# A change to a kernel

A Trainium2 kernel in raw Bass. Each change is traced through the code before it is run; then its result is given, and at the end why.

## The inputs

The reference program's inputs, by name, type and shape:

~~~text
L0_attn_x: float32 [32, 256, 128]
L0_attn_Wkqv: float32 [16, 128, 264]
L0_attn_bkqv: float32 [16, 264]
L0_attn_Wp: float32 [128, 128]
L0_attn_bp: float32 [128]
L0_ffn_gate_w: float32 [16, 128]
L0_ffn_e_bias: float32 [16]
L0_ffn_gate_proj: float32 [16, 64, 128]
L0_ffn_up_proj: float32 [16, 64, 128]
L0_ffn_down_proj: float32 [16, 128, 64]
L0_ffn_shared_gate_w: float32 [64, 128]
L0_ffn_shared_up_w: float32 [64, 128]
L0_ffn_shared_down_w: float32 [128, 64]
L1_attn_wq: float32 [128, 128]
L1_attn_wk: float32 [128, 128]
L1_attn_wv: float32 [128, 128]
L1_attn_wo: float32 [128, 128]
L1_ffn_w1: float32 [128, 512]
L1_ffn_b1: float32 [512]
L1_ffn_w2: float32 [512, 128]
L1_ffn_b2: float32 [128]
~~~

## The kernel

This version passes the check below. Parts that the changes do not touch are left out, as marked.

~~~python
from contextlib import ExitStack
import concourse.bass as bass
from concourse import mybir
ALU = mybir.AluOpType
ACT = mybir.ActivationFunctionType
F32 = mybir.dt.float32
BF16 = mybir.dt.bfloat16
F32R = mybir.dt.float32r
AX_X = mybir.AxisListType.X
P = 128
H = 16
DH = P // H
N = 256
TB = N // P
VW = DH + 1
LN_EPS = 1e-5
E = 16
INTER = 64
NG = 4
EG = E // NG
TOP_K = 4
TOPK_GROUP = 2
SCALING = 2.5
PAIRS = E // 2
BLOCKS = PAIRS + 1
CHUNK = 512
TC = CHUNK // P
WIDTH = 512
WB = WIDTH // P
PARTS = 3
BIG = 1e15
TINY = 1e-15
DEN_MIN = 1e-6
C_IDENT, C_MASK, C_ZSUM, C_LAST, C_SEL, C_WIDTH = 0, P, 2 * P, 3 * P, 4 * P, 4 * P + PAIRS * P
R_BP, R_EB, R_B2, R_WIDTH = 0, P, P + E, 2 * P + E
ROWS = 32
def after(engine, semaphore, count):
    if isinstance(count, int) and count <= 0:
        return
    engine.wait_ge(semaphore, count)
def pe_split_product(nc, out, hi, lo, other_hi, other_lo, stop):
    nc.tensor.matmul(out, hi, other_hi, start=True, stop=False)
    nc.tensor.matmul(out, hi, other_lo, start=False, stop=False)
    return nc.tensor.matmul(out, lo, other_hi, start=False, stop=stop)
class Names:
    def __init__(self, nc, stack):
        self.nc, self.stack = nc, stack
    def sb(self, name, shape, dt=F32):
        return self.stack.enter_context(self.nc.sbuf_tensor(name, shape, dt))
    def ps(self, name, shape, dt=F32):
        return self.stack.enter_context(self.nc.psum_tensor(name, shape, dt))
    def sem(self, name):
        return self.stack.enter_context(self.nc.semaphore(name))
def load_and_fold(nc, io, keep, tiles):
    with ExitStack() as stack:
        m = Names(nc, stack)
        consts = m.sb("consts_sb", [P, C_WIDTH])
# ... lines 58 to 90 left out
        for rows, pair in ((gate_rows, keep.gateT), (up_rows, keep.upT)):
# ... lines 92 to 94 left out
        down = down_cols[:, 0:E, :].rearrange("p (j e) i -> p j (e i)", e=2)
# ... lines 96 to 108 left out
        with nc.Block() as block:
            @block.sync
            def _(sp):
                sp.dma_start(keep.ident, io["consts"][:, C_IDENT:C_IDENT + P]).then_inc(consts_in, 16)
                sp.dma_start(consts[:, :], io["consts"]).then_inc(consts_in, 16)
# ... lines 114 to 145 left out
            def _(pool):
                nc.gpsimd.memset(ones_row[:, :], 1.0).then_inc(ones_set, 1)
                for part in keep.gateT + keep.upT:
                    nc.gpsimd.memset(part[:, PAIRS, INTER:P].bitcast(F32), 0.0).then_inc(ones_set, 1)
                nc.gpsimd.memset(keep.downT[:, PAIRS, :], 0.0).then_inc(ones_set, 1)
            @block.tensor
            def _(pe):
# ... lines 153 to 155 left out
                for n, (parts, cols, items, dst) in enumerate(jobs):
# ... lines 157 to 161 left out
                    for at, (c, lhsT, rhs) in enumerate(items):
                        if rhs is None:
                            rows = lhsT.shape[0]
                            last = nc.tensor.transpose(bank[i][0:parts, c], lhsT, keep.ident[0:rows, 0:rows])
                        else:
                            more = at > 0 and items[at - 1][0] == c
                            last = nc.tensor.matmul(bank[i][0:parts, c], lhsT, rhs, start=not more,
                                                    stop=at + 1 == len(items) or items[at + 1][0] != c)
                    last.then_inc(bank_full[i], 1)
            @block.vector
            def _(dve):
# ... lines 173 to 179 stand in the diff
                    dve.wait_ge(bank_full[i], count_at[i][n])
                    src = bank[i][0:parts, 0:cols]
                    scale = float(P) ** -0.5
                    if isinstance(dst, tuple):
                        hi, lo = dst
                        src = src.rearrange("p (a b) -> p a b", a=hi.shape[1])
                        scale = scale if n >= folds_from else 1.0
                        split += 1
                        dve.wait_ge(rounded, split)
                        ins = nc.vector.scalar_tensor_tensor(out=lo, in0=src, scalar=scale, in1=hi, op0=ALU.mult,
                                                             op1=ALU.subtract)
                    else:
# ... lines 192 to 195 left out
                        ins = nc.vector.tensor_copy(dst, src)
                    ins.then_inc(bank_read[i], 1)
# ... lines 198 to 202 left out
            def _(act):
# ... lines 204 to 212 left out
def rstd_of_all(nc, keep, tiles, name):
    with ExitStack() as stack:
        m = Names(nc, stack)
        std, eps = m.sb(f"std_{name}", [P, tiles]), m.sb(f"eps_{name}", [P, 1])
        eps_set, var_done, std_done = m.sem(f"eps_set_{name}"), m.sem(f"var_done_{name}"), m.sem(f"std_done_{name}")
        inverted = m.sem(f"inverted_{name}")
        with nc.Block() as block:
            @block.scalar
            def _(act):
                act.wait_ge(eps_set, 1)
                act.wait_ge(var_done, tiles)
                nc.scalar.activation(std[:, :], keep.mv[:, :, 1], ACT.Sqrt, bias=eps[:, 0:1]).then_inc(std_done, 1)
            @block.vector
            def _(dve):
                nc.vector.memset(eps[:, :], LN_EPS).then_inc(eps_set, 1)
                for t in range(tiles):
                    nc.vector.bn_aggr(keep.mv[:, t, :], keep.stats[:, t, :]).then_inc(var_done, 1)
                dve.wait_ge(std_done, 1)
                nc.vector.reciprocal(keep.rstd[:, :], std[:, :]).then_inc(inverted, 1)
                dve.wait_ge(inverted, 1)
                nc.vector.scalar_tensor_tensor(out=keep.shift[:, :], in0=keep.mv[:, :, 0], scalar=-1.0,
                                               in1=keep.rstd[:, :], op0=ALU.mult, op1=ALU.mult)
def causal_attention(nc, keep, batches):
    pairs = batches // 2
    PT = 2 * TB
# ... lines 238 to 246 left out
    with ExitStack() as stack:
        m = Names(nc, stack)
        xh = m.sb("xh0", [P, PT, P])
        xTs = m.sb("xTs0", [P, W2])
        ones = m.sb("ones0", [P, 4])
        x_hi = m.sb("x_hi", [P, 2, W2], F32R)
        x_lo = m.sb("x_lo", [P, 2, W2], F32R)
# ... lines 254 to 268 left out
        misc = m.ps("misc0", [P, 512])
        set_up, cleared = m.sem("set_up"), m.sem("cleared")
        xh_done, xh_turned, xTs_done = m.sem("xh_done"), m.sem("xh_turned"), m.sem("xTs_done")
        x_rounded, x_split, bp_added = m.sem("x_rounded"), m.sem("x_split"), m.sem("bp_added")
        v_ready, v_done = m.sem("v_ready"), m.sem("v_done")
        g_ready, g_taken, g_rounded, g_split = m.sem("g_ready"), m.sem("g_taken"), m.sem("g_rounded"), m.sem("g_split")
# ... lines 275 to 277 left out
        attn_turned, attnT_done, proj_ready, res_done = m.sem("attn_turned"), m.sem("attnT_done"), m.sem("proj_ready"), m.sem("res_done")
# ... lines 279 to 289 left out
        def pe_turn_x(pe, p):
            pe.wait_ge(xh_done, (p + 1) * PT)
            after(pe, res_done, p - 1)
            for t in range(PT):
                last = nc.tensor.transpose(misc[:, t * P:(t + 1) * P], xh[:, t, :], keep.ident)
            last.then_inc(xh_turned, 1)
# ... lines 296 to 369 left out
        def act_xT(act, p):
            act.wait_ge(xh_turned, p + 1)
            after(act, v_ready, p)
            after(act, x_split, p)
            nc.scalar.copy(xTs[:, :], misc[:, :]).then_inc(xTs_done, 1)
# ... lines 375 to 455 left out
        def dve_residual(dve, p):
            dve.wait_ge(proj_ready, p + 1)
            dve.wait_ge(bp_added, p + 1)
            xs = keep.x[:, bass.ds(p * PT, PT), :]
            nc.vector.tensor_tensor(xs, misc[:, :].rearrange("p (t d) -> p t d", t=PT), xs, ALU.add
                                    ).then_inc(res_done, 1)
        def dve_stats(dve, p):
            dve.wait_ge(res_done, p + 1)
            for t in range(PT):
                nc.vector.bn_stats(keep.stats[:, p * PT + t, :], keep.x[:, p * PT + t, :])
# ... lines 466 to 477 left out
        with nc.Block() as block:
            @block.tensor
            def _(pe):
# ... lines 481 to 518 left out
            def _(act):
# ... lines 520 to 539 left out
            def _(pool):
                nc.gpsimd.memset(xh[:, :, P - 1:P], 1.0).then_inc(set_up, 1)
# ... lines 542 to 561 left out
            def _(dve):
                dve_norm(dve, 0)
                def body(p, i, first, last):
                    for s in range(SLOTS):
# ... lines 566 to 572 left out
                        if not first:
# ... lines 574 to 577 left out
                            if s == PROJECT_AT + 1:
                                dve_stats(dve, p - 1)
# ... lines 580 to 583 left out
                    dve_turned(dve, END, s)
                dve_copy_o(dve, END, GROUPS - 1)
                for t in range(PT):
                    dve_normalise(dve, END, t)
                dve_residual(dve, END)
                dve_stats(dve, END)
def over_pairs(engine, pairs, body):
    body(0, True)
    if pairs > 1:
        body(1, False)
# ... lines 594 to 738 stand in the diff
        gated = m.sb("gated", [P, 2, CHUNK])
        inter = m.sb("inter", [P, 2, CHUNK])
# ... lines 741 to 790 stand in the diff
                                             x_hi[:, i, :], x_lo[:, i, :], True).then_inc(u_ready, 1)
# ... lines 792 to 864 stand in the diff
                                                        ALU.mult).then_inc(gated_done, 1)
                                dve.wait_ge(gated_done, c * PAIRS + j + 1)
                                dve.wait_ge(w_ready, c * PAIRS + j + 1)
                                nc.vector.tensor_tensor(inter[:, q, :], w_ps[q][:, :], gated[:, q, :],
                                                        ALU.mult).then_inc(inter_done, 1)
# ... lines 870 to 883 stand in the diff
    HP = H // 2
    PITCH = 64
    DROWS = 3 * DH + 4
    IROW, IROWS = 32, 6
    NORM_Q, NORM_K = 3 * DH, 3 * DH + 2
    W2 = 2 * N
    SPARE = 6
    RING = 12
    TURN = 3
    PRODUCTS = (0, 1, 2, 3)
# ... lines 894 to 897 left out
    with ExitStack() as stack:
        m = Names(nc, stack)
        xh = m.sb("xh3", [P, TB, P])
        xTs = m.sb("xTs3", [P, N])
# ... lines 902 to 918 left out
        misc = m.ps("misc3", [P, 512])
# ... lines 920 to 924 left out
        S_ = m.sem
        zeroed, v_cleared = S_("zeroed"), S_("v_cleared")
        xh_done, xh_turned, xT_done, qkv_ready = S_("xh_done3"), S_("xh_turned3"), S_("xT_done3"), S_("qkv_ready")
# ... lines 928 to 935 left out
        attn_turned, attnT_done, proj_ready, res_done = S_("attn_turned3"), S_("attnT_done3"), S_("proj_ready3"), S_("res_done3")
# ... lines 937 to 944 left out
        def pe_turn_x(pe, b):
            pe.wait_ge(xh_done, (b + 1) * TB)
            after(pe, res_done, b - 3)
            after(pe, hi_done, b * TB)
            after(pe, qkv_taken, b * TB)
            for j in range(TB):
                last = nc.tensor.transpose(misc[:, j * P:(j + 1) * P], xh[:, j, :], keep.ident)
            last.then_inc(xh_turned, 1)
        def pe_qkv(pe, b, j):
            pe.wait_ge(xT_done, b + 1)
# ... lines 955 to 958 left out
        def pe_turn_rows(pe, b, p):
# ... lines 960 to 962 left out
            for side in range(2):
                for j in range(TB):
                    at = (side * TB + j) * P
# ... lines 966 to 968 left out
        def pe_pairs(pe, b, p, i):
# ... lines 970 to 972 left out
            for j in range(TB):
                for ps, r0, n in ((d_ps, 0, DROWS), (i_ps, IROW, IROWS)):
                    for e in range(2):
                        at = slice(e * PITCH + r0, e * PITCH + r0 + n)
# ... lines 977 to 981 left out
        def pe_values(pe, b, g, i):
# ... lines 983 to 987 left out
            for j in range(TB):
                for q in range(GROUP):
                    out = o_ps[q * ROWS:(q + 1) * ROWS, (g % 2) * N:(g % 2 + 1) * N]
                    at = q % 2 * W2 + j * N
# ... lines 992 to 1014 left out
        def act_norm(act, b):
            after(act, xh_turned, b)
            for j in range(TB):
                t = b * TB + j
                nc.scalar.activation(xh[:, j, :], keep.x[:, t, :], ACT.Identity, bias=keep.shift_col(t),
                                     scale=keep.rstd_col(t)).then_inc(xh_done, 1)
        def act_xT(act, b):
            act.wait_ge(xh_turned, b + 1)
            after(act, qkv_ready, b * TB)
            nc.scalar.copy(xTs[:, :], misc[:, 0:N]).then_inc(xT_done, 1)
# ... lines 1025 to 1151 left out
        def dve_residual(dve, b):
            dve.wait_ge(proj_ready, b + 1)
            xs = keep.x[:, bass.ds(b * TB, TB), :]
            nc.vector.tensor_tensor(xs, misc[:, N:2 * N].rearrange("p (t d) -> p t d", t=TB), xs, ALU.add
                                    ).then_inc(res_done, 1)
        def dve_stats(dve, b):
            dve.wait_ge(res_done, b + 1)
            for j in range(TB):
                nc.vector.bn_stats(keep.stats[:, b * TB + j, :], keep.x[:, b * TB + j, :])
# ... lines 1161 to 1270 left out
                def body(b, i, one_before, two_before, three_before, one_after, two_after):
                    for p in PRODUCTS:
                        pool_product(pool, b, p, i)
                    for p in range(HP):
                        pool_sum(pool, b, p, i)
# ... lines 1276 to 1324 left out
def mlp(nc, io, keep, y_dram, tiles):
    pairs = tiles // (2 * TC)
    chunks = 2 * pairs
    with ExitStack() as stack:
        m = Names(nc, stack)
        xh = m.sb("xh4", [P, 2, TC, P])
        xTs = m.sb("xTs4", [P, 2, CHUNK])
# ... lines 1332 to 1335 left out
        x_ps = m.ps("x_ps4", [P, 512])
        h_ps = [m.ps(f"h_ps{i}", [P, 512]) for i in range(4)]
        y_ps = [m.ps(f"y_ps4{i}", [P, 512]) for i in range(2)]
        xh_done, xh_turned, xT_done = m.sem("xh_done4"), m.sem("xh_turned4"), m.sem("xT_done4")
# ... lines 1340 to 1343 left out
        with nc.Block() as block:
            @block.tensor
            def _(pe):
                def turn(c, i):
# ... lines 1348 to 1351 left out
                    last.then_inc(xh_turned, 1)
                def up(c, i, first):
                    pe.wait_ge(xT_done, c + 1)
# ... lines 1355 to 1359 left out
                def down(c, i):
# ... lines 1361 to 1369 left out
                def body(p, first):
                    for i in range(2):
                        c = 2 * p + i
                        turn(c, i)
                        if not (first and i == 0):
                            down(c - 1, 1 - i)
                        up(c, i, first)
# ... lines 1377 to 1379 left out
            def _(act):
                def body(p, first):
                    for i in range(2):
                        c = 2 * p + i
                        act.wait_ge(xh_turned, c + 1)
                        if not first:
                            act.wait_ge(h_ready, (c - 1) * WB)
                        nc.scalar.copy(xTs[:, i, :], x_ps[:, :]).then_inc(xT_done, 1)
                        for w in range(WB):
# ... lines 1389 to 1391 left out
                            nc.scalar.activation(hidden[:, i, w, :], h_ps[w][:, :], ACT.Relu,
                                                 bias=keep.b1T[:, w:w + 1]).then_inc(relu_done, 1)
                over_pairs(act, pairs, body)
            @block.vector
            def _(dve):
                b2 = keep.biases[:, R_B2:R_B2 + P].unsqueeze(1).to_broadcast([P, TC, P])
                def norm(c, i):
                    after(dve, xh_turned, c - 1)
                    for t in range(TC):
                        n = c * TC + t
                        nc.vector.tensor_scalar(xh[:, i, t, :], keep.x[:, n, :], keep.mv[:, n, 0:1],
                                                keep.rstd_col(n), ALU.subtract, ALU.mult).then_inc(xh_done, 1)
                def finish(p, i, first):
# ... lines 1405 to 1407 left out
                    nc.vector.tensor_tensor(y[:, i, :, :], keep.x[:, bass.ds(c * TC, TC), :], b2,
                                            ALU.add).then_inc(bias_added, 1)
                    dve.wait_ge(bias_added, c + 1)
                    dve.wait_ge(y_ready, c + 1)
                    nc.vector.tensor_tensor(y[:, i, :, :], y_ps[i][:, :].rearrange("p (t d) -> p t d", t=TC),
                                            y[:, i, :, :], ALU.add).then_inc(y_done, 1)
                def body(p, first):
                    norm(2 * p, 0)
                    if not first:
                        finish(p - 1, 1, False)
                    norm(2 * p + 1, 1)
                    finish(p, 0, first)
# ... lines 1420 to 1422 left out
            def _(sp):
# ... lines 1424 to 1426 left out
                def body(p, first):
                    for i in range(2):
                        c = 2 * p + i
                        sp.wait_ge(y_done, c + 1)
                        sp.dma_start(dram[:, bass.ds(c * TC, TC), :], y[:, i, :, :]).then_inc(stored[i], 16)
                over_pairs(sp, pairs, body)
                for i in range(2):
                    sp.wait_ge(stored[i], 16 * pairs)
class Kept:
    def __init__(self, m, tiles):
        self.x = m.sb("x", [P, tiles, P])
        self.mv = m.sb("mv", [P, tiles, 2])
        self.rstd = m.sb("rstd", [P, tiles])
        self.shift = m.sb("shift", [P, tiles])
        self.stats = m.sb("stats", [P, tiles, 6])
        self.ident_f = m.sb("ident", [P, P])
        self.ident = self.ident_f[:, :]
        self.ident_bf = m.sb("ident_bf", [P, P], BF16)
        self.biases = m.sb("biases", [P, R_WIDTH])
        self.qkvoT = m.sb("qkvoT", [P, 4, P])
# ... lines 1447 to 1453 stand in the diff
        self.wp = m.sb("wp", [P, P])
        self.gateT = tuple(m.sb(f"gateT_{part}", [P, BLOCKS, P], F32R) for part in ("hi", "lo"))
        self.upT = tuple(m.sb(f"upT_{part}", [P, BLOCKS, P], F32R) for part in ("hi", "lo"))
        self.downT = m.sb("downT", [P, BLOCKS, P])
        self.routerT = m.sb("routerT", [P, E])
    def shift_col(self, t):
# ... lines 1460 to 1469 stand in the diff
        keep = Kept(Names(nc, stack), tiles)
        with ExitStack() as first:
            keep.first_block(Names(nc, first))
            load_and_fold(nc, io, keep, tiles)
            rstd_of_all(nc, keep, tiles, "attn")
# ... lines 1475 to 1484 stand in the diff
        if stop >= 4:
            rstd_of_all(nc, keep, tiles, "mlp")
            mlp(nc, io, keep, out, tiles)
            return
        stored = stack.enter_context(nc.semaphore("stored"))
        with nc.Block() as block:
            @block.sync
            def _(sp):
                y = out.rearrange("b (j p) d -> p (b j) d", p=P)
                sp.dma_start(y, keep.x[:, :, :]).then_inc(stored, 16)
                sp.wait_ge(stored, 16)
def constants():
    import numpy as np
    c = np.zeros((P, C_WIDTH), np.float32)
# ... lines 1499 to 1504 left out
    for part in range(PARTS):
# ... lines 1506 to 1528 left out
~~~

## The check

Each version is built for the chip and then run in the instruction-level simulator with its race detector on. The run must end, and the outputs must be finite and agree with the reference within bounds. A version can fail by a data race, a semaphore race, a deadlock, NaN or inf, wrong values, a read of memory that it has not written, or a refusal by the build. The simulator fills memory that was never written with NaN and refuses most reads of bytes that still belong to an earlier tile.

## Change 1, to the kernel above

~~~diff
--- before.py
+++ after.py
@@ -173,7 +173,7 @@
                 dve.wait_ge(consts_in, 32)
                 nc.vector.tensor_copy(keep.ident_bf[:, :], keep.ident)
                 nc.vector.tensor_copy(keep.mask_bf[:, :], consts[:, C_MASK:C_MASK + P])
-                nc.vector.tensor_copy(keep.sel_bf[:, :], consts[0:PARTS * E, C_SEL:C_WIDTH])
+                nc.vector.tensor_copy(keep.sel[:, :], consts[0:2 * E, C_SEL:C_WIDTH])
                 split = 0
                 for n, (parts, cols, items, dst) in enumerate(jobs):
                     i = n % 4
@@ -594,145 +594,41 @@
     if pairs > 2:
         with engine.Fori(2, pairs) as p:
             body(p, False)
-def route(nc, keep, wide, tiles):
+def over_pairs_ahead(engine, pairs, body):
+    body(0, True, pairs > 1)
+    if pairs > 2:
+        with engine.Fori(1, pairs - 1) as p:
+            body(p, False, True)
+    if pairs > 1:
+        body(pairs - 1, False, False)
+def moe(nc, keep, tiles):
     pairs = tiles // (2 * TC)
+    chunks = 2 * pairs
+    T2 = 2 * TC
+    PARTS_OF_ROUTE = 11
+    TAKEN = (0, 4, 16, 23, 29, 35, 41, 47, 53, 59, 62, 68)
+    STEPS = TAKEN[-1]
+    TURN_AT, LOGITS_AT, WEIGHTS_AT = (1, 3), (2, 4), 6
+    SCORE_AT, SPLIT_AT, ROUTE_AT = 5, (2, 14), 6
     with ExitStack() as stack:
         m = Names(nc, stack)
         xh = m.sb("xh1", [P, 2, TC, P])
         xTs = m.sb("xTs1", [P, 2, CHUNK])
-        logits = m.sb("logits", [P, tiles, E])
-        score = m.sb("score", [P, tiles, E])
-        choice = m.sb("choice", [P, tiles, E])
-        rank = m.sb("rank", [P, tiles, E])
-        test = m.sb("test", [P, tiles, E])
-        hi2 = m.sb("hi2", [P, tiles, NG, 2])
-        sum2 = m.sb("sum2", [P, tiles, NG, 2])
-        gscore = m.sb("gscore", [P, tiles, NG])
-        grank = m.sb("grank", [P, tiles, NG])
-        gtest = m.sb("gtest", [P, tiles, NG])
-        total = m.sb("total", [P, tiles])
-        inv = m.sb("inv", [P, tiles])
-        x_ps = [m.ps(f"x_ps{i}", [P, 512]) for i in range(2)]
-        l_ps = [m.ps(f"l_ps{i}", [P, 512]) for i in range(2)]
-        xh_done, xh_turned = m.sem("xh_done1"), m.sem("xh_turned1")
-        xTs_done, xT_done = m.sem("xTs_done1"), m.sem("xT_done1")
-        l_ready, l_copied = m.sem("l_ready"), m.sem("l_copied")
-        scored, step = m.sem("scored"), m.sem("route_step")
-        with nc.Block() as block:
-            @block.tensor
-            def _(pe):
-                def body(p, first):
-                    for i in range(2):
-                        c = 2 * p + i
-                        pe.wait_ge(xh_done, (c + 1) * TC)
-                        if not first:
-                            pe.wait_ge(xTs_done, c - 1)
-                            pe.wait_ge(xT_done, c - 1)
-                        for t in range(TC):
-                            last = nc.tensor.transpose(x_ps[i][:, t * P:(t + 1) * P], xh[:, i, t, :], keep.ident)
-                        last.then_inc(xh_turned, 1)
-                        pe.wait_ge(xTs_done, c + 1)
-                        if not first:
-                            pe.wait_ge(l_copied, c - 1)
-                        for t in range(TC):
-                            last = nc.tensor.matmul(l_ps[i][:, t * E:(t + 1) * E], xTs[:, i, t * P:(t + 1) * P],
-                                                    keep.routerT[:, :], start=True, stop=True)
-                        last.then_inc(l_ready, 1)
-                over_pairs(pe, pairs, body)
-            @block.scalar
-            def _(act):
-                def body(p, first):
-                    for i in range(2):
-                        c = 2 * p + i
-                        act.wait_ge(xh_turned, c + 1)
-                        if not first:
-                            act.wait_ge(l_ready, c - 1)
-                        nc.scalar.copy(xTs[:, i, :], x_ps[i][:, :]).then_inc(xTs_done, 1)
-                        act.wait_ge(xTs_done, c + 1)
-                        nc.scalar.copy(wide.xT[:, c, :], xTs[:, i, :]).then_inc(xT_done, 1)
-                over_pairs(act, pairs, body)
-                act.wait_ge(l_copied, 2 * pairs)
-                nc.scalar.activation(score[:, :, :], logits[:, :, :], ACT.Sigmoid).then_inc(scored, 1)
-            @block.vector
-            def _(dve):
-                def norm(c, i):
-                    for t in range(TC):
-                        n = c * TC + t
-                        nc.vector.tensor_scalar(xh[:, i, t, :], keep.x[:, n, :], keep.mv[:, n, 0:1],
-                                                keep.rstd_col(n), ALU.subtract, ALU.mult).then_inc(xh_done, 1)
-                def body(p, first):
-                    for i in range(2):
-                        c = 2 * p + i
-                        if not first:
-                            dve.wait_ge(xh_turned, c - 1)
-                        norm(c, i)
-                    for i in range(2):
-                        c = 2 * p + i
-                        dve.wait_ge(l_ready, c + 1)
-                        nc.vector.tensor_copy(logits[:, bass.ds(c * TC, TC), :],
-                                              l_ps[i][:, 0:TC * E].rearrange("p (t e) -> p t e", t=TC)
-                                              ).then_inc(l_copied, 1)
-                over_pairs(dve, pairs, body)
-                steps = [0]
-                def then(ins):
-                    steps[0] += 1
-                    ins.then_inc(step, 1)
-                    dve.wait_ge(step, steps[0])
-                v = nc.vector
-                dve.wait_ge(scored, 1)
-                bias = keep.biases[:, R_EB:R_EB + E].unsqueeze(1).to_broadcast([P, tiles, E])
-                then(v.tensor_tensor(choice[:, :, :], score[:, :, :], bias, ALU.add))
-                quad = choice[:, :, :].rearrange("p t (g h a) -> p t g h a", g=NG, h=2)
-                flat = lambda ap: ap.rearrange("p t g h -> p (t g h)")
-                half = choice[:, :, :].rearrange("p t (q a) -> p (t q) a", a=2)
-                hi2f, sum2f = flat(hi2[:, :, :, :]), flat(sum2[:, :, :, :])
-                v.tensor_tensor(hi2f, half[:, :, 0], half[:, :, 1], ALU.max)
-                then(v.tensor_tensor(sum2f, half[:, :, 0], half[:, :, 1], ALU.add))
-                hi2p = hi2[:, :, :, :].rearrange("p t g h -> p (t g) h")
-                sum2p = sum2[:, :, :, :].rearrange("p t g h -> p (t g) h")
-                gs = gscore[:, :, :].rearrange("p t g -> p (t g)")
-                gt = gtest[:, :, :].rearrange("p t g -> p (t g)")
-                v.tensor_tensor(gs, hi2p[:, :, 0], hi2p[:, :, 1], ALU.add)
-                then(v.tensor_tensor(gt, sum2p[:, :, 0], sum2p[:, :, 1], ALU.max))
-                then(v.tensor_tensor(gs, gs, gt, ALU.max))
-                def ranks(values, rank, test, width):
-                    for e in range(width):
-                        ins = v.memset(rank[:, :, e:e + 1], float(width - 1 - e))
-                    then(ins)
-                    for d in range(1, width):
-                        lo, hi = slice(0, width - d), slice(d, width)
-                        then(v.tensor_tensor(test[:, :, lo], values[:, :, lo], values[:, :, hi], ALU.is_ge))
-                        then(v.tensor_tensor(rank[:, :, lo], rank[:, :, lo], test[:, :, lo], ALU.subtract))
-                        then(v.tensor_tensor(rank[:, :, hi], rank[:, :, hi], test[:, :, lo], ALU.add))
-                ranks(gscore, grank, gtest, NG)
-                then(v.tensor_scalar(gtest[:, :, :], grank[:, :, :], float(TOPK_GROUP), None, ALU.is_lt))
-                grouped = choice[:, :, :].rearrange("p t (g a) -> p (t g) a", g=NG)
-                then(v.tensor_tensor(grouped, grouped,
-                                     gtest[:, :, :].rearrange("p t g -> p (t g)").unsqueeze(2)
-                                     .to_broadcast([P, tiles * NG, EG]), ALU.mult))
-                ranks(choice, rank, test, E)
-                then(v.scalar_tensor_tensor(out=test[:, :, :], in0=rank[:, :, :], scalar=float(TOP_K),
-                                            in1=score[:, :, :], op0=ALU.is_lt, op1=ALU.mult))
-                then(v.tensor_reduce(total[:, :], test[:, :, :], AX_X, ALU.add))
-                then(v.tensor_scalar(total[:, :], total[:, :], 1e-20, None, ALU.add))
-                then(v.reciprocal(inv[:, :], total[:, :]))
-                then(v.scalar_tensor_tensor(out=rank[:, :, :], in0=test[:, :, :], scalar=SCALING,
-                                            in1=inv[:, :].unsqueeze(2).to_broadcast([P, tiles, E]),
-                                            op0=ALU.mult, op1=ALU.mult))
-                v.memset(wide.weight[:, tiles:tiles + TC, :], 0.0)
-                v.memset(wide.xT[:, tiles // TC, :], 0.0)
-                for part in range(PARTS):
-                    w = wide.weight[:, 0:tiles, part * E:(part + 1) * E]
-                    then(v.tensor_copy(w, rank[:, :, :]))
-                    if part < PARTS - 1:
-                        then(v.tensor_tensor(rank[:, :, :], rank[:, :, :], w, ALU.subtract))
-def experts(nc, keep, wide, tiles):
-    pairs = tiles // (2 * TC)
-    chunks = 2 * pairs
-    with ExitStack() as stack:
-        m = Names(nc, stack)
-        wst = m.sb("wst", [P, 2, TC, PARTS * E], BF16)
-        wT = m.sb("wT", [PARTS * E, 2, CHUNK], BF16)
+        logits = m.sb("logits", [P, T2, E])
+        score = m.sb("score", [P, T2, E])
+        choice = m.sb("choice", [P, T2, E])
+        rank = m.sb("rank", [P, T2, E])
+        test = m.sb("test", [P, T2, E])
+        hi2 = m.sb("hi2", [P, T2, NG, 2])
+        sum2 = m.sb("sum2", [P, T2, NG, 2])
+        gscore = m.sb("gscore", [P, T2, NG])
+        grank = m.sb("grank", [P, T2, NG])
+        gtest = m.sb("gtest", [P, T2, NG])
+        total = m.sb("total", [P, T2])
+        inv = m.sb("inv", [P, T2])
+        level = m.sb("level", [P, E])
+        wst = m.sb("wst", [P, T2, 2 * E], F32R)
+        wT = m.sb("wT", [2 * E, 2, CHUNK], F32R)
         x_hi = m.sb("x_hi2", [P, 2, CHUNK], F32R)
         x_lo = m.sb("x_lo2", [P, 2, CHUNK], F32R)
         act_g = m.sb("act_g", [P, 2, CHUNK])
@@ -741,50 +637,156 @@
         g_ps = [m.ps(f"eg_ps{i}", [P, 512]) for i in range(2)]
         u_ps = [m.ps(f"eu_ps{i}", [P, 512]) for i in range(2)]
         w_ps = [m.ps(f"ew_ps{i}", [P, 512]) for i in range(2)]
-        wT_ps = m.ps("wT_ps", [P, 1024], BF16)
+        misc = m.ps("misc1", [P, 512])
         y_ps = m.ps("y_ps", [P, 512])
+        xh_done, xh_turned, xTs_done = m.sem("xh_done1"), m.sem("xh_turned1"), m.sem("xTs_done1")
+        l_ready, l_copied, scored = m.sem("l_ready"), m.sem("l_copied"), m.sem("scored")
+        levels_set, step, wst_done = m.sem("levels_set"), m.sem("route_step"), m.sem("wst_done")
+        w_turned, wT_done = m.sem("w_turned"), m.sem("wT_done")
         x_rounded, x_split = m.sem("x_rounded2"), m.sem("x_split")
-        wst_done, w_turned, wT_done = m.sem("wst_done"), m.sem("w_turned"), m.sem("wT_done")
         g_ready, u_ready, w_ready = m.sem("eg_ready"), m.sem("eu_ready"), m.sem("ew_ready")
         silu_done, gated_done, inter_done = m.sem("silu_done"), m.sem("gated_done"), m.sem("inter_done")
         down_done, res_done = m.sem("down_done"), m.sem("res_done2")
+        def pe_turn_x(pe, c, i):
+            pe.wait_ge(xh_done, (c + 1) * TC)
+            if i == 0:
+                after(pe, wT_done, c - 1)
+            else:
+                pe.wait_ge(l_copied, c)
+            for t in range(TC):
+                last = nc.tensor.transpose(misc[:, t * P:(t + 1) * P], xh[:, i, t, :], keep.ident)
+            last.then_inc(xh_turned, 1)
+        def pe_logits(pe, c, i):
+            pe.wait_ge(xTs_done, c + 1)
+            for t in range(TC):
+                last = nc.tensor.matmul(misc[:, t * E:(t + 1) * E], xTs[:, i, t * P:(t + 1) * P], keep.routerT[:, :],
+                                        start=True, stop=True)
+            last.then_inc(l_ready, 1)
+        def pe_turn_weights(pe, c, i, pair, taken):
+            pe.wait_ge(wst_done, pair + 1)
+            after(pe, wT_done, c)
+            pe.wait_ge(l_copied, taken)
+            for t in range(TC):
+                last = nc.tensor.transpose(misc[0:2 * E, t * P:(t + 1) * P], wst[:, i * TC + t, :].bitcast(F32), keep.ident)
+            last.then_inc(w_turned, 1)
+        def pe_down(pe, n, j, q, c, first):
+            pe.wait_ge(inter_done, n + 1)
+            if j == 0 and not first:
+                pe.wait_ge(res_done, c)
+            for t in range(TC):
+                last = nc.tensor.matmul(y_ps[:, t * P:(t + 1) * P], inter[:, q, t * P:(t + 1) * P],
+                                        keep.downT[:, j, :], start=(j == 0 and t == 0),
+                                        stop=(j == BLOCKS - 1), skip_group_check=True)
+            last.then_inc(down_done, 1)
+        def act_norm(act, c, i):
+            after(act, xh_turned, c - 1)
+            for t in range(TC):
+                n = c * TC + t
+                nc.scalar.activation(xh[:, i, t, :], keep.x[:, n, :], ACT.Identity, bias=keep.shift_col(n),
+                                     scale=keep.rstd_col(n)).then_inc(xh_done, 1)
+        def act_xT(act, c, i):
+            act.wait_ge(xh_turned, c + 1)
+            after(act, x_split, c - 1)
+            after(act, l_ready, c - 1)
+            nc.scalar.copy(xTs[:, i, :], misc[:, :]).then_inc(xTs_done, 1)
+        def act_logits(act, c, i):
+            act.wait_ge(l_ready, c + 1)
+            nc.scalar.copy(logits[:, i * TC:(i + 1) * TC, :], misc[:, 0:TC * E].rearrange("p (t e) -> p t e", t=TC)
+                           ).then_inc(l_copied, 1)
+        def act_score(act, r):
+            act.wait_ge(l_copied, 2 * r + 2)
+            after(act, wst_done, r)
+            nc.scalar.activation(score[:, :, :], logits[:, :, :], ACT.Sigmoid).then_inc(scored, 1)
+        def act_wT(act, c, i):
+            act.wait_ge(w_turned, c + 1)
+            after(act, w_ready, (c - 1) * PAIRS)
+            nc.scalar.copy(wT[:, i, :], misc[0:2 * E, :]).then_inc(wT_done, 1)
+        def dve_route(dve, r, part):
+            taken = [r * STEPS + TAKEN[part]]
+            def then(ins):
+                taken[0] += 1
+                ins.then_inc(step, 1)
+                dve.wait_ge(step, taken[0])
+            v = nc.vector
+            def ranks(values, rank, test, width, distances):
+                if distances[0] == 1:
+                    first = level[:, E - width:E].unsqueeze(1).to_broadcast([P, T2, width])
+                    then(v.tensor_copy(rank[:, :, :], first))
+                for d in distances:
+                    lo, hi = slice(0, width - d), slice(d, width)
+                    then(v.tensor_tensor(test[:, :, lo], values[:, :, lo], values[:, :, hi], ALU.is_ge))
+                    then(v.tensor_tensor(rank[:, :, lo], rank[:, :, lo], test[:, :, lo], ALU.subtract))
+                    then(v.tensor_tensor(rank[:, :, hi], rank[:, :, hi], test[:, :, lo], ALU.add))
+            gs = gscore[:, :, :].rearrange("p t g -> p (t g)")
+            gt = gtest[:, :, :].rearrange("p t g -> p (t g)")
+            if part == 0:
+                dve.wait_ge(scored, r + 1)
+                bias = keep.biases[:, R_EB:R_EB + E].unsqueeze(1).to_broadcast([P, T2, E])
+                then(v.tensor_tensor(choice[:, :, :], score[:, :, :], bias, ALU.add))
+                half = choice[:, :, :].rearrange("p t (q a) -> p (t q) a", a=2)
+                hi2f = hi2[:, :, :, :].rearrange("p t g h -> p (t g h)")
+                sum2f = sum2[:, :, :, :].rearrange("p t g h -> p (t g h)")
+                v.tensor_tensor(hi2f, half[:, :, 0], half[:, :, 1], ALU.max)
+                then(v.tensor_tensor(sum2f, half[:, :, 0], half[:, :, 1], ALU.add))
+                hi2p = hi2[:, :, :, :].rearrange("p t g h -> p (t g) h")
+                sum2p = sum2[:, :, :, :].rearrange("p t g h -> p (t g) h")
+                v.tensor_tensor(gs, hi2p[:, :, 0], hi2p[:, :, 1], ALU.add)
+                then(v.tensor_tensor(gt, sum2p[:, :, 0], sum2p[:, :, 1], ALU.max))
+                then(v.tensor_tensor(gs, gs, gt, ALU.max))
+            elif part == 1:
+                ranks(gscore, grank, gtest, NG, range(1, NG))
+                then(v.tensor_scalar(gtest[:, :, :], grank[:, :, :], float(TOPK_GROUP), None, ALU.is_lt))
+                grouped = choice[:, :, :].rearrange("p t (g a) -> p (t g) a", g=NG)
+                then(v.tensor_tensor(grouped, grouped, gt.unsqueeze(2).to_broadcast([P, T2 * NG, EG]), ALU.mult))
+            elif part < PARTS_OF_ROUTE - 1:
+                ranks(choice, rank, test, E, range(2 * part - 3, min(2 * part - 1, E)))
+            else:
+                then(v.scalar_tensor_tensor(out=test[:, :, :], in0=rank[:, :, :], scalar=float(TOP_K),
+                                            in1=score[:, :, :], op0=ALU.is_lt, op1=ALU.mult))
+                then(v.tensor_reduce(total[:, :], test[:, :, :], AX_X, ALU.add))
+                then(v.tensor_scalar(total[:, :], total[:, :], 1e-20, None, ALU.add))
+                then(v.reciprocal(inv[:, :], total[:, :]))
+                then(v.scalar_tensor_tensor(out=rank[:, :, :], in0=test[:, :, :], scalar=SCALING,
+                                            in1=inv[:, :].unsqueeze(2).to_broadcast([P, T2, E]),
+                                            op0=ALU.mult, op1=ALU.mult))
+                after(dve, w_turned, 2 * r)
+                then(v.tensor_copy(wst[:, :, 0:E], rank[:, :, :]))
+                v.tensor_tensor(wst[:, :, E:2 * E], rank[:, :, :], wst[:, :, 0:E], ALU.subtract).then_inc(wst_done, 1)
+            assert taken[0] == r * STEPS + TAKEN[part + 1] if isinstance(r, int) else True
+        def dve_split_x(dve, c, i):
+            dve.wait_ge(xTs_done, c + 1)
+            after(dve, u_ready, (c - 1) * BLOCKS)
+            nc.vector.tensor_copy(x_hi[:, i, :], xTs[:, i, :]).then_inc(x_rounded, 1)
+            dve.wait_ge(x_rounded, c + 1)
+            nc.vector.tensor_tensor(x_lo[:, i, :], xTs[:, i, :], x_hi[:, i, :], ALU.subtract).then_inc(x_split, 1)
+        def dve_residual(dve, c):
+            dve.wait_ge(down_done, (c + 1) * BLOCKS)
+            xs = keep.x[:, bass.ds(c * TC, TC), :]
+            nc.vector.tensor_tensor(xs, y_ps[:, :].rearrange("p (t d) -> p t d", t=TC), xs, ALU.add).then_inc(res_done, 1)
+        def dve_stats(c):
+            for t in range(TC):
+                nc.vector.bn_stats(keep.stats[:, c * TC + t, :], keep.x[:, c * TC + t, :])
         with nc.Block() as block:
             @block.tensor
             def _(pe):
-                def weights_staged(c):
-                    pe.wait_ge(wst_done, c + 1)
-                    after(pe, wT_done, c)
-                def turn_weights(i):
-                    for t in range(TC):
-                        last = nc.tensor.transpose(wT_ps[0:PARTS * E, t * P:(t + 1) * P], wst[:, i, t, :],
-                                                   keep.ident_bf[:, :])
-                    last.then_inc(w_turned, 1)
-                def down(n, j, q, c, first):
-                    pe.wait_ge(inter_done, n + 1)
-                    if j == 0 and not first:
-                        pe.wait_ge(res_done, c)
-                    for t in range(TC):
-                        last = nc.tensor.matmul(y_ps[:, t * P:(t + 1) * P], inter[:, q, t * P:(t + 1) * P],
-                                                keep.downT[:, j, :], start=(j == 0 and t == 0),
-                                                stop=(j == BLOCKS - 1), skip_group_check=True)
-                    last.then_inc(down_done, 1)
-                def body(p, first):
+                for c in range(2):
+                    pe_turn_x(pe, c, c)
+                    pe_logits(pe, c, c)
+                pe_turn_weights(pe, 0, 0, 0, 2)
+                def body(p, first, ahead):
                     for i in range(2):
                         c = 2 * p + i
                         for j in range(BLOCKS):
-                            q = (i * BLOCKS + j) % 2
+                            at = i * BLOCKS + j
+                            q = at % 2
                             n = c * BLOCKS + j
                             early = first and i == 0
-                            if j == 6:
-                                weights_staged(c + 1)
                             if not (early and j < 2):
                                 pe.wait_ge(silu_done, n - 1)
                             if j == 0:
                                 pe.wait_ge(x_split, c + 1)
                             pe_split_product(nc, g_ps[q][:, :], keep.gateT[0][:, j, :], keep.gateT[1][:, j, :],
                                              x_hi[:, i, :], x_lo[:, i, :], True).then_inc(g_ready, 1)
-                            if j == 6:
-                                turn_weights(1 - i)
                             if not (early and j < 2):
                                 pe.wait_ge(inter_done, n - 1)
                             pe_split_product(nc, u_ps[q][:, :], keep.upT[0][:, j, :], keep.upT[1][:, j, :],
@@ -792,73 +794,85 @@
                             if j < PAIRS:
                                 if j == 0:
                                     pe.wait_ge(wT_done, c + 1)
-                                nc.tensor.matmul(w_ps[q][:, :], keep.sel_bf[:, j * P:(j + 1) * P], wT[:, i, :],
+                                nc.tensor.matmul(w_ps[q][:, :], keep.sel[:, j * P:(j + 1) * P], wT[:, i, :],
                                                  start=True, stop=True).then_inc(w_ready, 1)
+                            if ahead and at in TURN_AT:
+                                pe_turn_x(pe, 2 * p + 2 + TURN_AT.index(at), TURN_AT.index(at))
+                            if ahead and at in LOGITS_AT:
+                                pe_logits(pe, 2 * p + 2 + LOGITS_AT.index(at), LOGITS_AT.index(at))
+                            if at == WEIGHTS_AT:
+                                pe_turn_weights(pe, c + 1, 1, p, 2 * p + 4 if ahead else chunks)
                             if j > 0:
-                                down(n - 1, j - 1, 1 - q, c, early)
+                                pe_down(pe, n - 1, j - 1, 1 - q, c, early)
                             elif not early:
-                                down(n - 1, BLOCKS - 1, 1 - q, c - 1, False)
-                weights_staged(0)
-                turn_weights(0)
-                over_pairs(pe, pairs, body)
-                down(chunks * BLOCKS - 1, BLOCKS - 1, 1, chunks - 1, False)
+                                pe_down(pe, n - 1, BLOCKS - 1, 1 - q, c - 1, False)
+                    if ahead:
+                        pe_turn_weights(pe, 2 * p + 2, 0, p + 1, 2 * p + 4)
+                over_pairs_ahead(pe, pairs, body)
+                pe_down(pe, chunks * BLOCKS - 1, BLOCKS - 1, 1, chunks - 1, False)
             @block.scalar
             def _(act):
-                def copy_weights(c, i):
-                    act.wait_ge(w_turned, c + 1)
-                    after(act, w_ready, (c - 1) * PAIRS)
-                    nc.scalar.copy(wT[:, i, :], wT_ps[0:PARTS * E, 0:CHUNK]).then_inc(wT_done, 1)
-                def body(p, first):
+                for c in range(2):
+                    act_norm(act, c, c)
+                for c in range(2):
+                    act_xT(act, c, c)
+                    act_logits(act, c, c)
+                act_score(act, 0)
+                act_wT(act, 0, 0)
+                def body(p, first, ahead):
                     for i in range(2):
                         c = 2 * p + i
                         for j in range(BLOCKS):
-                            if j == 7:
-                                copy_weights(c + 1, 1 - i)
-                            q = (i * BLOCKS + j) % 2
+                            at = i * BLOCKS + j
+                            q = at % 2
                             n = c * BLOCKS + j
+                            if ahead:
+                                if at < 2:
+                                    act_norm(act, 2 * p + 2 + at, at)
+                                if at - 1 in TURN_AT:
+                                    act_xT(act, 2 * p + 2 + TURN_AT.index(at - 1), TURN_AT.index(at - 1))
+                                if at - 1 in LOGITS_AT:
+                                    act_logits(act, 2 * p + 2 + LOGITS_AT.index(at - 1), LOGITS_AT.index(at - 1))
+                            if at == WEIGHTS_AT + 1:
+                                act_wT(act, c + 1, 1)
                             act.wait_ge(g_ready, n + 1)
                             if not (first and i == 0 and j < 2):
                                 act.wait_ge(inter_done, n - 1)
                             nc.scalar.activation(act_g[:, q, :], g_ps[q][:, :], ACT.Silu).then_inc(silu_done, 1)
-                copy_weights(0, 0)
-                over_pairs(act, pairs, body)
+                            if ahead and at == SCORE_AT:
+                                act_score(act, p + 1)
+                    if ahead:
+                        act_wT(act, 2 * p + 2, 0)
+                over_pairs_ahead(act, pairs, body)
+            @block.gpsimd
+            def _(pool):
+                for e in range(E):
+                    nc.gpsimd.memset(level[:, e:e + 1], float(E - 1 - e)).then_inc(levels_set, 1)
             @block.vector
             def _(dve):
-                def stage_weights(c, i):
-                    after(dve, w_turned, c - 1)
-                    nc.vector.tensor_copy(wst[:, i, :, :], wide.weight[:, bass.ds(c * TC, TC), :]).then_inc(wst_done, 1)
-                def split_x(c, i):
-                    after(dve, u_ready, (c - 1) * BLOCKS)
-                    nc.vector.tensor_copy(x_hi[:, i, :], wide.xT[:, c, :]).then_inc(x_rounded, 1)
-                    dve.wait_ge(x_rounded, c + 1)
-                    nc.vector.tensor_tensor(x_lo[:, i, :], wide.xT[:, c, :], x_hi[:, i, :], ALU.subtract
-                                            ).then_inc(x_split, 1)
-                def residual(c):
-                    dve.wait_ge(down_done, (c + 1) * BLOCKS)
-                    nc.vector.tensor_tensor(keep.x[:, bass.ds(c * TC, TC), :],
-                                            y_ps[:, :].rearrange("p (t d) -> p t d", t=TC),
-                                            keep.x[:, bass.ds(c * TC, TC), :], ALU.add).then_inc(res_done, 1)
-                def statistics(c):
-                    for t in range(TC):
-                        nc.vector.bn_stats(keep.stats[:, c * TC + t, :], keep.x[:, c * TC + t, :])
-                def body(p, first):
+                dve_split_x(dve, 0, 0)
+                dve.wait_ge(levels_set, E)
+                for part in range(PARTS_OF_ROUTE):
+                    dve_route(dve, 0, part)
+                def body(p, first, ahead):
                     for i in range(2):
                         c = 2 * p + i
                         for j in range(BLOCKS):
-                            q = (i * BLOCKS + j) % 2
+                            at = i * BLOCKS + j
+                            q = at % 2
                             n = c * BLOCKS + j
-                            if j == 1 and not (first and i == 0):
-                                residual(c - 1)
-                            if j == 4:
-                                stage_weights(c + 1, 1 - i)
-                            if j == 5:
-                                split_x(c + 1, 1 - i)
+                            early = first and i == 0
+                            if j == 1 and not early:
+                                dve_residual(dve, c - 1)
+                            if at == SPLIT_AT[0]:
+                                dve_split_x(dve, 2 * p + 1, 1)
+                            if ahead and at == SPLIT_AT[1]:
+                                dve_split_x(dve, 2 * p + 2, 0)
                             dve.wait_ge(silu_done, n + 1)
                             dve.wait_ge(u_ready, n + 1)
-                            early = first and i == 0 and j < 2
-                            if not early:
+                            if not (early and j < 2):
                                 dve.wait_ge(down_done, n - 1)
-                            if j == 2 and not (first and i == 0):
+                            if j == 2 and not early:
                                 dve.wait_ge(res_done, c)
                             if j < PAIRS:
                                 nc.vector.tensor_tensor(gated[:, q, :], u_ps[q][:, :], act_g[:, q, :],
@@ -870,14 +884,14 @@
                             else:
                                 nc.vector.tensor_tensor(inter[:, q, :], u_ps[q][:, :], act_g[:, q, :],
                                                         ALU.mult).then_inc(inter_done, 1)
-                            if j == 2 and not (first and i == 0):
-                                statistics(c - 1)
-                split_x(0, 0)
-                stage_weights(0, 0)
-                over_pairs(dve, pairs, body)
-                residual(chunks - 1)
+                            if j == 2 and not early:
+                                dve_stats(c - 1)
+                            if ahead and 0 <= at - ROUTE_AT < PARTS_OF_ROUTE:
+                                dve_route(dve, p + 1, at - ROUTE_AT)
+                over_pairs_ahead(dve, pairs, body)
+                dve_residual(dve, chunks - 1)
                 dve.wait_ge(res_done, chunks)
-                statistics(chunks - 1)
+                dve_stats(chunks - 1)
 def hyperbolic_attention(nc, keep, batches):
     GROUP = 4
     GROUPS = H // GROUP
@@ -1447,7 +1461,7 @@
         self.b1T = m.sb("b1T", [P, WB])
     def first_block(self, m):
         self.mask_bf = m.sb("mask_bf", [P, P], BF16)
-        self.sel_bf = m.sb("sel_bf", [PARTS * E, PAIRS * P], BF16)
+        self.sel = m.sb("sel", [2 * E, PAIRS * P], F32R)
         self.fold_hi = m.sb("fold_hi", [P, H, P], F32R)
         self.fold_lo = m.sb("fold_lo", [P, H, P], F32R)
         self.wv0 = m.sb("wv0", [P, P])
@@ -1460,10 +1474,6 @@
         return self.shift[:, bass.ds(t, 1)] if not isinstance(t, int) else self.shift[:, t:t + 1]
     def rstd_col(self, t):
         return self.rstd[:, bass.ds(t, 1)] if not isinstance(t, int) else self.rstd[:, t:t + 1]
-class Wide:
-    def __init__(self, m, tiles):
-        self.xT = m.sb("xT_all", [P, tiles // TC + 1, CHUNK])
-        self.weight = m.sb("weight", [P, tiles + TC, PARTS * E], BF16)
 def two_blocks(nc, io, out, batches, stop=9):
     tiles = batches * TB
     with ExitStack() as stack:
@@ -1475,10 +1485,8 @@
             if stop >= 1:
                 causal_attention(nc, keep, batches)
             if stop >= 2:
-                wide = Wide(Names(nc, first), tiles)
                 rstd_of_all(nc, keep, tiles, "moe")
-                route(nc, keep, wide, tiles)
-                experts(nc, keep, wide, tiles)
+                moe(nc, keep, tiles)
         if stop >= 3:
             rstd_of_all(nc, keep, tiles, "hyp")
             hyperbolic_attention(nc, keep, batches)
~~~

### Trace

1. The diff, hunk by hunk.
- `load_and_fold`: `keep.sel[:, :]` takes `consts[0:2 * E, C_SEL:C_WIDTH]`, replacing bf16 `sel_bf` with its 48 rows.
- `route` and `experts` merge into `moe`. `over_pairs_ahead` drives it. Route buffers shrink to T2 = 8 tiles; `level` is new; `wst` and `wT` become F32R.
- PSUM: `misc` replaces `wT_ps`. Semaphores `xh_done`, `xh_turned`, `xTs_done`, `l_ready`, `l_copied`, `scored`, `levels_set` and `step` now live beside the expert ones.
- PE, ACT and DVE bodies are rewritten and a Pool body is new; the next pair's routing runs inside this pair's 18 blocks.
- `first_block`: `sel` is [32, 1024] F32R. `Wide` goes, and `two_blocks` calls `moe`.

2. Operands and space. `sel` is copied by VectorE into F32R and wT by `nc.scalar.copy(wT[:, i, :], misc[0:2 * E, :])`, so both matmul operands are written as F32R and both have 32 rows. The weight transpose reads `wst[...].bitcast(F32)` into F32 `misc` with F32 `keep.ident`: input [128, 32], output [32, 128], legal. PSUM banks: g 2, u 2, w 2, misc 1, y 1 = 8, exactly the eight the Trainium skill gives. `sel` grows by 2 KiB per partition; the removed `xT_all` and `weight` free space in the same scope. The full total cannot be formed. GpSimd touches only `level`, in SBUF.

3. Does two-part weight selection still give the weights? The constants loop is left out; rows 0 to 31 are parts 0 and 1 if each part occupies E rows, as the former 48-row copy suggests. `wst` holds the rounded value and `rank - hi`. The sum of the two products restores the weight to close to fp32, by the same scheme as `x_hi`, `x_lo`.

4. Do the step counts match TAKEN? Part 0: choice, sum2, gt, gs = 4. Part 1: one copy + 3·3 + 2 = 12, so 16. Part 2: 1 + 2·3 = 7, so 23. Parts 3 to 8: 6 each, giving 29, 35, 41, 47, 53, 59. Part 9: `range(15, 16)`, 3, so 62. Part 10: test, total, total, inv, rank, wst hi = 6, so 68. All entries agree; the next pair starts at `r * STEPS`, one 68 further on. No wait is ahead of its increments.

5. Rank seeding. `level[:, e]` = 15 - e, written by Pool with 16 increments; DVE waits `levels_set, E` once. `level[:, E - width:E]` is 3..0 for width 4 and 15..0 for 16, the old memset values. Part 1 leaves the mask in `gtest`, and `gt` is a view of those bytes, so the mask multiply is unchanged.

6. Normalisation on ACT. `act_norm` computes x·rstd + shift, with shift = -mean·rstd from `rstd_of_all`, which runs just before as its own block for "moe". It reads x chunk 2p+2 or 2p+3; `dve_residual` in that body writes only chunks 2p-1 and 2p. Disjoint. Slot reuse of `xh`: `after(act, xh_turned, c - 1)` with c = 2 needs 1, so chunk 0 has been turned.

7. Bank `misc`, prologue: can PE write it while ACT reads?
- turn 0 → `xh_turned` 1 → ACT xT 0 → `xTs_done` 1 → logits 0 → ACT copy, `l_copied` 1.
- turn 1 waits `l_copied` 1; logits 1 waits `xTs_done` 2; the weight turn waits `l_copied` 2 and `wst_done` 1.
Every write follows the previous read, through a completion semaphore.

8. Bank `misc`, middle trip p = 1 (chunks 2, 3; ahead chunks 4, 5).
- at 1: turn 4 waits `wT_done` 3, so wT of chunks 0, 1, 2 has been copied out; chunk 2's turn was the tail of body 0.
- at 2: logits 4 waits `xTs_done` 5. at 3: turn 5 waits `l_copied` 5. at 4: logits 5 waits `xTs_done` 6.
- at 6: weights of chunk 3 wait `l_copied` 6 and `wT_done` 3.
- tail: weights of chunk 4 wait `wT_done` 4 and `wst_done` 3.
The last pair runs no turns of x; at 6 it waits `l_copied` = chunks, already reached. Each matmul for logits uses start=True and accumulates nothing, so the shared bank's cleared bits do no harm.

9. Slot reuse elsewhere. `xTs` slot 0 for chunk 4 waits `x_split` 3 and `l_ready` 3: both readers of chunk 2 are done. Slot 1 for chunk 5 waits 4 and 4: chunk 3. `x_hi` slot 0 for chunk 4 waits `u_ready` 27 = three chunks of nine, and g precedes u on PE, whose matmuls complete in order by the Trainium skill's TensorE page. `wT` slot 1 for chunk 3 waits `w_ready` 16, chunks 0 and 1. `wst` for r = 2 waits `w_turned` 4, chunks 0 to 3. `score` for r = 2 waits `wst_done` 2, after the last read of score by part 10 of r = 1. `logits` are rewritten by ACT, the engine that read them for score, and only after `act_wT`, whose `w_turned` wait depends on that score.

10. RAW on one engine, where the Trainium skill warns that the VectorE drain does not protect a read. `hi2` has no increment of its own, but `sum2` after it on the strict-FIFO queue increments `step` and is waited for. `gs` before `gt` is covered the same way. wst hi goes through `then` before the lo subtraction. ACT's score waits `l_copied, 2 * r + 2`. Closed.

11. Deadlock, body p, items by `at`.
- PE 2 needs ACT's xT at 2, after silu 1, which needs inter through -1; DVE's -1 needs down through -3. Available.
- PE 4 needs ACT's xT at 4: silu 3 needs inter 1, and `x_split` 2p+2 needs DVE's split at 2, placed before DVE's own waits of item 2. DVE 1 needs the residual of c-1, whose last down PE issues at item 0. Available.
- PE 3 needs the logits copy at ACT 3, after silu 2, inter 0. PE 6 needs the copy at ACT 5, after silu 4, inter 2. Available.
- PE 9 needs wT from ACT 7, after silu 6, inter 4, and `x_split` 2p+2. Available.
- DVE route part 0 after item 6 needs `scored` from ACT 5, which needs `l_copied` 2p+4 and `wst_done` p+1. Available.
- PE tail needs `wst_done` p+2 from DVE after item 16; DVE 16 needs down through 14, and PE has issued through 16. ACT's tail wT follows silu 17, inter 15. No cycle.

12. Loops and semaphores. `over_pairs_ahead` covers pair 0, then 1..pairs-2, then the last; for one pair `ahead` is False and prologue counts suffice. The assertion is skipped for a loop register. Each new semaphore has one incrementing engine: ACT for xh_done, xTs_done, l_copied, scored, wT_done; PE for xh_turned, l_ready, w_turned; DVE for step, wst_done; Pool for levels_set. No wait can be met by a different engine's increments.

13. Weighing. No printed line gives a fault. The riskiest new access is the three-way reuse of `misc`; it closes by `pe.wait_ge(xTs_done, c + 1)`, `pe.wait_ge(l_copied, taken)`, `pe.wait_ge(l_copied, c)`, `after(pe, wT_done, c - 1)` and `after(pe, wT_done, c)`. Remaining doubt rests on the omitted constants and on how the builder lowers the many register-valued step waits inside the loop. The forecast is a pass.

Verdict before the run: it passes the check (chance of passing: 83 in 100).

### Result

The version passed the check. It also gave the right result on a Trainium2 chip.

## Why change 1 passed

A near version deadlocked:

~~~text
DeadlockException: Deadlock detected!
simulate(): machine quiescent with 6 timeline(s) still parked — deadlock:
  Core 0: DVE waits for ACT, ACT waits for PE, PE waits for DVE.
  The program has branches, so an instruction said to be still to come may never run.
  Core 0: DVE is stuck at I-8692 (EventSemaphore, just before kernel.py:878): silu_done (Sem172) is 7 and must be >= 8. ACT I-8104 (Activation, kernel.py:841) would add 1, but comes 2 instructions after I-8101, where ACT is stuck; 46 more instructions would add to it.
[cut]
~~~

From that version to this one:

~~~diff
--- before.py
+++ after.py
@@ -663,8 +663,8 @@
                                         start=True, stop=True)
             last.then_inc(l_ready, 1)
-        def pe_turn_weights(pe, c, i, routed):
-            pe.wait_ge(wst_done, routed)
+        def pe_turn_weights(pe, c, i, pair, taken):
+            pe.wait_ge(wst_done, pair + 1)
             after(pe, wT_done, c)
-            pe.wait_ge(l_copied, 2 * routed)
+            pe.wait_ge(l_copied, taken)
             for t in range(TC):
                 last = nc.tensor.transpose(misc[0:2 * E, t * P:(t + 1) * P], wst[:, i * TC + t, :].bitcast(F32), keep.ident)
@@ -773,5 +773,5 @@
                     pe_turn_x(pe, c, c)
                     pe_logits(pe, c, c)
-                pe_turn_weights(pe, 0, 0, 1)
+                pe_turn_weights(pe, 0, 0, 0, 2)
                 def body(p, first, ahead):
                     for i in range(2):
@@ -802,5 +802,5 @@
                                 pe_logits(pe, 2 * p + 2 + LOGITS_AT.index(at), LOGITS_AT.index(at))
                             if at == WEIGHTS_AT:
-                                pe_turn_weights(pe, c + 1, 1, p + 2 if ahead else pairs)
+                                pe_turn_weights(pe, c + 1, 1, p, 2 * p + 4 if ahead else chunks)
                             if j > 0:
                                 pe_down(pe, n - 1, j - 1, 1 - q, c, early)
@@ -808,5 +808,5 @@
                                 pe_down(pe, n - 1, BLOCKS - 1, 1 - q, c - 1, False)
                     if ahead:
-                        pe_turn_weights(pe, 2 * p + 2, 0, p + 2)
+                        pe_turn_weights(pe, 2 * p + 2, 0, p + 1, 2 * p + 4)
                 over_pairs_ahead(pe, pairs, body)
                 pe_down(pe, chunks * BLOCKS - 1, BLOCKS - 1, 1, chunks - 1, False)
~~~

The easiest place to break is the weight turn inside the ahead body. At `at == WEIGHTS_AT` (6) PE turns chunk 2p+1, whose weights belong to pair p, which was routed before the body began. The line that keeps it right is `pe.wait_ge(wst_done, pair + 1)` with `pair` = p. For p = 0 it asks for 1, reached in the prologue. The other guard, `pe.wait_ge(l_copied, taken)`, has the same value in both versions: 2p+4 ahead, `chunks` last.

The near version passed `p + 2 if ahead`, so body 0 asked for `wst_done` 2 at item 6. The second increment comes from `dve_route` part 10, after DVE item 16 (`ROUTE_AT` 6 + 10). PE stops; ACT stops, likely in `act_wT` at item 7 on `w_turned` 2, which only that turn supplies; so the eighth Silu is not issued. DVE finishes item 6 and route part 0, then stalls at item 7 on `silu_done`, printed as 7 and needing 8. That is the message's ring DVE, ACT, PE. The code holds a second ring: part 10 itself waits `w_turned` 2r = 2, so wst cannot be overwritten before the turn that was waiting for it. The deciding rule comes from the code: a wait must name a count whose producer does not depend on that wait or on anything the waiter issues after it.

The trace in hindsight. The forecast was right. Step 11 decided it, by walking the items of body p, but it left out the wait the near version broke: for PE 6 it names only "the copy at ACT 5" and not `wst_done` p+1, nor part 10's wait on `w_turned` 2(p+1). Step 8 omits `wst_done` at item 6 as well, so the pass was reached without closing this risk. Step 3 rested on the left-out constants loop; the result, simulator and chip both, settles that doubt and the register-valued step waits for the sizes that were run.

To carry over. When routing for the next pair is interleaved with this pair's work, check for each semaphore wait which pair's data that consumer really needs, and that the producer of that count sits before, not after, anything waiting on the consumer.
